# A change to a kernel

A Trainium2 kernel in raw Bass. Each change is traced through the code before it is run; then its result is given, and at the end why.

## The inputs

From the reference program:

~~~python
kernel_name = 'mk_decoder_postln_d1_seqx_r4_5cdad1'
~~~

The reference program's inputs, by name, type and shape:

~~~text
x: float32 [16, 256, 512]
ctx_2048: float32 [16, 256, 512]
L0_xattn_ssm_kernel: float32 [32, 512]
L0_xattn_D: float32 [32]
L0_ffn_router_w: float32 [16, 512]
L0_ffn_router_bias: float32 [16]
L0_ffn_Wu: float32 [16, 512, 256]
L0_ffn_Wg: float32 [16, 512, 256]
L0_ffn_Wd: float32 [16, 256, 512]
L0_ffn_Su: float32 [1, 512, 512]
L0_ffn_Sg: float32 [1, 512, 512]
L0_ffn_Sd: float32 [1, 512, 512]
~~~

## The kernel

This version passes the check below. Parts that the changes do not touch are left out, as marked.

~~~python
from contextlib import ExitStack
import concourse.bass as bass
import concourse.mybir as mybir
F32 = mybir.dt.float32
F32R = mybir.dt.float32r
I32 = mybir.dt.int32
U32 = mybir.dt.uint32
ALU = mybir.AluOpType
ACT = mybir.ActivationFunctionType
AX = mybir.AxisListType
P = 128
EPS = 1e-5
def wait(eng, sem, count):
    if not (isinstance(count, int) and count <= 0):
        eng.wait_ge(sem, count)
# ... lines 16 to 18 left out
def pipelined(eng, n, ring, steps):
    deepest = max(lag for _, lag in steps)
    first = max(1, -(-deepest // ring))
    for k in range(first * ring):
        for step, lag in steps:
            if k >= lag:
                step(k - lag, (k - lag) % ring, (k - lag) // ring)
    with eng.Fori(first, n // ring) as i:
        for k in range(ring):
            for step, lag in steps:
                step(i * ring + (k - lag), (k - lag) % ring, i + (k - lag) // ring)
    for k in range(deepest):
        for step, lag in steps:
            if lag > k:
                t = n + k - lag
                step(t, t % ring, t // ring)
def decoder_layer(nc, x, ctx, conv_kernel, conv_d, router_w, router_b, w_up, w_gate, w_down,
                  s_up, s_gate, s_down, out, phases=9):
    B, N, D = x.shape
    SEG, HD = 128, 32
    NSEG = B * N // SEG
    HALF = SEG // 2
    NC = D // P
    PAIRS = D // (2 * HD)
    SCALE = float(HD) ** -0.5
    H, L = conv_kernel.shape
# ... lines 45 to 47 left out
    NT = B * N // P
# ... lines 49 to 53 left out
    E, TOPK = router_w.shape[0], 2
# ... lines 55 to 59 left out
    GT = 512 // P
    GROUPS = NT // GT
    WC = NC + FC
    WR = 4
    WS = WC * 512
    ZP = 64
    ZR = NX * P // H // ZP
    x_rows = x.rearrange("b n d -> (b n) d")
    x1r = nc.dram_tensor("x1_reversed", (B * N, D), F32).ap()
    krev = nc.dram_tensor("kernel_reversed", (H, KW), F32)
    krev_rows = krev.ap()
    hankel = bass.AP(krev, 0, [[KW, H], [1, P], [1, L]])
    x2r = nc.dram_tensor("x2_rows", (NT * P, D), F32).ap()
    x2s = nc.dram_tensor("x2_with_shared", (NT * P, D), F32).ap()
    xg = nc.dram_tensor("sorted_rows", (NX * P, D), F32).ap()
    yg = nc.dram_tensor("sorted_results", (NX * P, D), F32).ap()
    with ExitStack() as scope:
        def sem(name):
            return scope.enter_context(nc.semaphore(name))
        def keep(name, shape, dt=F32):
            return scope.enter_context(nc.sbuf_tensor(name, shape, dt))
        ps = scope.enter_context(nc.psum_tensor("ps", [P, 8, 512], F32))
# ... lines 82 to 89 stand in the diff
        n_ve = keep("n_ve", [P, 8])
        n_ln = keep("n_ln", [P, 8])
        n_y0 = keep("n_y0", [P, 8])
        n_t = keep("n_t", [P, 8, 2])
        n_rstd = keep("n_rstd", [P, 8])
        n_nb = keep("n_nb", [P, 8])
        p_kern = keep("p_kern", [H, L])
        p_d = keep("p_d", [H, 1])
        p_rev = keep("p_rev", [H, KW])
        r_slot = keep("r_slot", [P, TOPK, NT], U32)
        r_w = keep("r_w", [P, TOPK, NT])
        r_wait = keep("r_wait", [1, NX], I32)
        r_off = keep("r_off", [1, NX], I32)
        r_end = keep("r_end", [1, E + WR], I32)
# ... lines 104 to 109 stand in the diff
        m_sw = e_w[:].rearrange("p two w -> p (two w)").rearrange("p (n c w) -> p n c w", n=3, c=NC)
        a_scope = ExitStack()
        def sba(name, shape, dt=F32):
            return a_scope.enter_context(nc.sbuf_tensor(name, shape, dt))
        AR = 8
        a_x = sba("a_x", [P, AR, D])
# ... lines 116 to 119 left out
        a_x1 = sba("a_x1", [P, 4, D])
# ... lines 121 to 125 left out
        def sbc(name, shape, dt=F32):
            return c_scope.enter_context(nc.sbuf_tensor(name, shape, dt))
        CR = 8
        c_k = sbc("c_k", [P, 4, D])
        c_xr = sbc("c_xr", [P, CR, D])
        c_g = sbc("c_g", [P, 4, L])
        c_gh = sbc("c_gh", [P, 2, L], F32R)
        c_gl = sbc("c_gl", [P, 2, L], F32R)
        c_kT = sbc("c_kT", [P, 2, NC, EXT * B])
        c_qT = sbc("c_qT", [P, 2, NC, EXT * B])
        c_kv = sbc("c_kv", [P, 2, NC, KV])
        c_kvh = sbc("c_kvh", [P, 2, NC, KV], F32R)
        c_kvl = sbc("c_kvl", [P, 2, NC, KV], F32R)
# ... lines 139 to 146 stand in the diff
        def sbm(name, shape, dt=F32):
            return m_scope.enter_context(nc.sbuf_tensor(name, shape, dt))
        sbm("e_ws_first", [P, 2 * WS], F32R)
        m_swh = sbm("m_swh", [P, 3, NC, 512], F32R)
        m_swl = sbm("m_swl", [P, 3, NC, 512], F32R)
        m_x = sbm("m_x", [P, 2, GT, D])
# ... lines 153 to 158 left out
        r_iota = sbm("r_iota", [P, E])
        r_iotat = sbm("r_iotat", [1, NX])
        r_tri = sbm("r_tri", [P, P])
        r_ones = sbm("r_ones", [P, NT * E])
        r_lb, r_m, r_pos, r_tot = (sbm(f"r_t{i}", [P, NT * E]) for i in range(4))
        r_s0 = sbm("r_s0", [P, NT])
        r_e1, r_e2, r_e3, r_e4 = (sbm(f"r_e{i}", [P, E]) for i in range(4))
        r_ei = sbm("r_ei", [P, E], I32)
        m_scope.close()
        e_scope = ExitStack()
        def sbe(name, shape, dt=F32):
            return e_scope.enter_context(nc.sbuf_tensor(name, shape, dt))
        e_ws = sbe("e_ws", [P, WR * 2 * WS], F32R)
        e_xTh = sbe("e_xTh", [P, 2, D], F32R)
        e_xTl = sbe("e_xTl", [P, 2, D], F32R)
# ... lines 174 to 177 left out
        e_y = sbe("e_y", [P, XR, D])
        r_t = sbe("r_t", [P, NT * E])
        r_s1, r_s2, r_s3 = (sbe(f"r_u{i}", [P, NT]) for i in range(3))
        e_scope.close()
# ... lines 182 to 188 stand in the diff
        l_st, l_mv, l_ve = sem("stats_ready"), sem("moments_ready"), sem("variance_eps_ready")
        l_ln, l_y0, l_nt = sem("log_ready"), sem("rstd_guess_ready"), sem("newton_steps")
        l_nm = sem("norm_scales_ready")
        s_held = sem("lone_waits_passed")
# ... lines 193 to 198 left out
        x_in = [sem(f"x_rows_loaded{u}") for u in range(AR)]
        X1_IN = NSEG // AR * 32
        LAST_IN = X1_IN + H // AR * 16
# ... lines 202 to 217 left out
        X2_OUT = NSEG // 4 * 32
# ... lines 219 to 225 left out
        c_z = sem("c_terms_ready")
        c_o = sem("c_fold_done")
        c_ad = sem("c_residual_added")
        c_x2 = sem("c_x2_made")
# ... lines 230 to 237 stand in the diff
        r_sh, r_ex = sem("r_logits_shifted"), sem("r_exp_done")
        r_mk, r_cn, r_cc = sem("r_mask_ready"), sem("r_counts_in_psum"), sem("r_counts_copied")
        r_sl, r_done = sem("r_slots_ready"), sem("r_tables_ready")
        r_sc = [sem(f"rows_sorted{u}") for u in range(2)]
# ... lines 242 to 244 left out
        m_sto = [sem(f"m_rows_stored{u}") for u in range(2)]
# ... lines 246 to 258 left out
        o_in = [sem(f"o_gathered{u}") for u in range(OR)]
        o_a1, o_a2 = sem("o_first_expert_added"), sem("o_second_expert_added")
        o_ym = sem("o_rows_made")
        o_sto = [sem(f"o_stored{u}") for u in range(OG)]
# ... lines 263 to 277 left out
        def _(sp):
# ... lines 279 to 281 left out
            def load(s, u, r):
                wait(sp, a_x1m, s - AR + 1)
                for p, rows in enumerate(halves(x_rows, s)):
                    sp.dma_start(a_x[p * HALF:(p + 1) * HALF, u, :], rows).then_inc(x_in[u], 16)
# ... lines 286 to 289 left out
            def load_constants(s, u, r):
                if isinstance(s, int) and s == 0:
# ... lines 292 to 294 left out
                    sp.dma_start(r_b[:], bass.AP(router_b.tensor, router_b.offset, [[0, P], [1, E]])).then_inc(r_bin, 16)
# ... lines 296 to 302 left out
            for u in range(4):
                sp.wait_ge(x_out[u], 32 * NSEG // 4)
            after_attention(sp)
            def load_head(h, u, r):
# ... lines 307 to 312 left out
                wait(sp, c_x2, h - CR + 1)
                sp.dma_start(c_xr[:, u, :], rows_of_head(x1r, h)).then_inc(x_in[u], 16)
                sp.dma_start(xg.rearrange("(h p r) d -> h p r d", h=H, p=ZP)[bass.ds(h, 1)].rearrange(
                    "o p r d -> (o p) r d"), zeros[:].unsqueeze(1).to_broadcast([ZP, ZR, D])).then_inc(s_fill, 16)
            sp.wait_ge(s_zero, 1)
            def store_x2(h, u, r):
                sp.wait_ge(c_x2, h + 1)
                sp.dma_start(x2r[bass.ds(h * P, P)], c_n[:, u % 4]).then_inc(x_out[u % 4], 16)
            pipelined(sp, H, CR, [(load_head, 0), (store_x2, 7)])
            sp.wait_ge(s_fill, 16 * H)
            for u in range(4):
                sp.wait_ge(x_out[u], X2_OUT + 16 * H // 4)
# ... lines 325 to 327 left out
            def load_group(g, u, r):
                wait(sp, m_sto[u], r * 16)
                sp.dma_start(m_x[:, u], group_rows(x2r, g)).then_inc(m_xs[u], 16)
            def store_group(g, u, r):
                sp.wait_ge(m_ad, (g + 1) * GT)
                sp.dma_start(group_rows(x2s, g), m_x[:, u]).then_inc(m_sto[u], 16)
            load_group(0, 0, 0)
            load_group(1, 1, 0)
            with sp.Fori(1, GROUPS // 2) as i:
# ... lines 337 to 339 left out
            for u in range(2):
                store_group(GROUPS - 2 + u, u, GROUPS // 2 - 1)
            for u in range(2):
                sp.wait_ge(r_sc[u], 16 * TOPK * NT // 2)
# ... lines 344 to 346 left out
            def load_sorted(t, u, r):
                if isinstance(t, int) and t < XR:
                    return
                wait(sp, e_xT, t - XR + 1)
                sp.dma_start(e_x[:, u], xg[bass.ds(t * P, P)]).then_inc(e_xin[u], 16)
# ... lines 352 to 367 stand in the diff
            def rows_T(s, u, r):
                pe.wait_ge(x_in[u], (r + 1) * 32)
                wait(pe, a_xTs, s)
                for c in range(NC):
                    last = nc.tensor.transpose(ps[:, 0, c * P:(c + 1) * P],
                                               a_x[:, u, c * P:(c + 1) * P], ident[:])
                last.then_inc(a_xTp, 1)
            def scores(s, u, r):
# ... lines 376 to 378 left out
                for c in range(NC):
                    for j in (0, 2, 1, 3):
                        par = j % 2
                        g = a_xT[HD * j:HD * (j + 1), u % 2, c, par * HALF:(par + 1) * HALF]
                        last = nc.tensor.matmul(
                            ps[par * HALF:(par + 1) * HALF, bank + j // 2, c * HALF:(c + 1) * HALF],
                            g, g, start=True, stop=True)
                last.then_inc(a_sc, 1)
            def probs_T(s, u, r):
                pe.wait_ge(a_pr, s + 1)
                wait(pe, a_pTs, s)
                for k in range(PAIRS):
                    last = nc.tensor.transpose(ps[:, 5 + k // 4, (k % 4) * P:(k % 4 + 1) * P],
                                               a_bd[:, u % 2, k, :], ident[:])
                last.then_inc(a_pTp, 1)
            def attend(s, u, r):
                pe.wait_ge(a_pTs, s + 1)
                wait(pe, a_ad, s * 2)
                for k in range(PAIRS):
                    f = (k % NC) * P + (k // NC) * 2 * HD
                    last = nc.tensor.matmul(ps[:, 7, f:f + 2 * HD], a_bdT[:, u % 2, k, :], a_x[:, u, f:f + 2 * HD],
                                            start=True, stop=True)
                last.then_inc(a_at, 1)
            pipelined(pe, NSEG, AR, [(rows_T, 0), (probs_T, 3), (scores, 1), (attend, 3)])
            after_attention(pe)
            pe.wait_ge(r_in, 16)
# ... lines 405 to 411 stand in the diff
                last.then_inc(done, 1)
            def context_T(h, u, r):
                pe.wait_ge(ck_in[u % 4], (r * 2 + u // 4 + 1) * 16)
                wait(pe, c_kTs, h * 2)
                wait(pe, c_qTs, (h - 1) * 2)
                rows_of_features(c_k[:, u % 4], 0, c_kTp)
            def query_T(h, u, r):
                pe.wait_ge(x_in[u], X1_IN + (r + 1) * 16)
                pe.wait_ge(c_kTs, H * 2 if isinstance(h, int) and h == H - 1 else (h + 2) * 2)
                wait(pe, c_qTs, h * 2)
                rows_of_features(c_xr[:, u], 0, c_qTp)
            def x2_T(h, u, r):
                pe.wait_ge(c_x2, h + 1)
# ... lines 425 to 437 stand in the diff
                for half, (lo, hi) in enumerate(((0, KV_MID), (KV_MID, KV))):
                    acc = ps[:, 2 + 2 * (c % 2) + half, 0:hi - lo]
                    n = 0
                    for m in range(NC - c):
                        g = slice((c + m) * P, (c + m + 1) * P)
                        for a, b in ((c_gh, c_kvh), (c_gh, c_kvl), (c_gl, c_kvh)):
                            last = nc.tensor.matmul(acc, a[:, u % 2, g], b[:, u % 2, m, lo:hi],
                                                    start=(n == 0), stop=(n == 3 * (NC - c) - 1))
                            n += 1
                last.then_inc(c_y, 1)
            def fold(h, u, c):
# ... lines 449 to 454 left out
                for n, z in enumerate(terms):
                    last = nc.tensor.matmul(acc, z, ident[:], start=(n == 0), stop=(n == len(terms) - 1),
                                            is_transpose=True)
                last.then_inc(c_o, 1)
# ... lines 459 to 476 left out
            def tile_T(j):
                def run(g, u, r):
# ... lines 479 to 482 left out
                    for c in range(NC):
                        last = nc.tensor.transpose(ps[:, j % 2, c * P:(c + 1) * P],
                                                   m_x[:, u, j, c * P:(c + 1) * P], ident[:])
                    last.then_inc(m_xT, 1)
                return run
            def up_gate(g, u, r):
                pe.wait_ge(m_xTld, (g + 1) * GT)
                pe.wait_ge(m_wl, 2)
                for j in range(SC):
                    wait(pe, m_hd, g * SC + (j - 1))
                    for w in range(2):
                        n = 0
                        for c in range(NC):
                            for a, b in ((m_swh, m_xTh), (m_swh, m_xTl), (m_swl, m_xTh)):
                                last = nc.tensor.matmul(ps[:, 4 + 2 * (j % 2) + w, :], a[:, w, c, j * P:(j + 1) * P],
                                                        b[:, c, :], start=(n == 0), stop=(n == 3 * NC - 1))
                                n += 1
                    last.then_inc(m_ug, 1)
            def down(j):
                def run(g, u, r):
# ... lines 503 to 507 left out
                    for c in range(SC):
                        pe.wait_ge(m_hl, g * SC + (c + 1))
                        for a, b in ((m_hTh, m_swh), (m_hTh, m_swl), (m_hTl, m_swh)):
                            last = nc.tensor.matmul(ps[:, 2 + j % 2, :], a[:, c, j * P:(j + 1) * P], b[:, 2, c, :],
                                                    start=(n == 0), stop=(n == 3 * SC - 1))
                            n += 1
                    last.then_inc(m_y, 1)
# ... lines 515 to 518 left out
            def hidden_T(t, u, r):
                pe.wait_ge(e_hd, t + 1)
                wait(pe, e_hTld, t - 1)
                for c in range(FC):
                    last = nc.tensor.transpose(ps[:, 4 + u % 2, c * P:(c + 1) * P],
                                               e_h[:, u % 2, c * P:(c + 1) * P], ident[:])
                last.then_inc(e_hT, 1)
            def sorted_T(t, u, r):
                pe.wait_ge(e_xin[u], (r + 1) * 16)
                wait(pe, e_xTld, t - 1)
                for c in range(NC):
                    last = nc.tensor.transpose(ps[:, u % 2, c * P:(c + 1) * P],
                                               e_x[:, u, c * P:(c + 1) * P], ident[:])
                last.then_inc(e_xT, 1)
            def product(bank, high, low, off, row0, rows):
                n = 0
                for c in range(rows):
                    wh = e_ws[:, bass.ds(off + (row0 + c) * 512, 512)]
                    wl = e_ws[:, bass.ds(off + WS + (row0 + c) * 512, 512)]
                    for a, b in ((high, wh), (high, wl), (low, wh)):
                        last = nc.tensor.matmul(bank, a[:, c * P:(c + 1) * P], b,
# ... lines 540 to 542 left out
            def sorted_up_gate(t, u, r):
                ready = pe.value_load(r_wait[0:1, bass.ds(t, 1)], min_val=1, max_val=E)
# ... lines 545 to 558 left out
        def _(act):
# ... lines 560 to 569 left out
            def copy_probsT(s, u, r):
                act.wait_ge(a_pTp, s + 1)
                wait(act, a_at, s - 1)
                nc.scalar.activation(a_bdT[:, u % 2].rearrange("p k t -> p (k t)"),
                                     ps[:, 5:7, :].rearrange("p b t -> p (b t)"), ACT.Copy).then_inc(a_pTs, 1)
            def rstd_guess(s, u, r):
                act.wait_ge(l_ve, s + 1)
                nc.scalar.activation(n_ln[:, u:u + 1], n_ve[:, u:u + 1], ACT.Ln).then_inc(l_ln, 1)
                act.wait_ge(l_ln, s + 1)
                nc.scalar.activation(n_y0[:, u:u + 1], n_ln[:, u:u + 1], ACT.Exp, scale=-0.5
                                     ).then_inc(l_y0, 1)
            def normalise(s, u, r):
                act.wait_ge(l_nm, s + 1)
                wait(act, x_out[u % 4], r * 64 + u // 4 * 32)
                nc.scalar.activation(a_x1[:, u % 4, ::-1], a_x[:, u, :], ACT.Identity,
                                     bias=n_nb[:, u:u + 1], scale=n_rstd[:, u:u + 1]
                                     ).then_inc(a_x1m, 1)
            pipelined(act, NSEG, AR, [(copy_xT, 0), (copy_probsT, 3), (exp, 1), (rstd_guess, 4), (normalise, 5)])
            after_attention(act)
            def copy_T(bank, dst, u, ready, done, h):
                act.wait_ge(ready, h + 1)
                src = ps[:, bank, :].rearrange("p (c w) -> p c w", w=W)
# ... lines 592 to 598 stand in the diff
            def copy_q(h, u, r):
                wait(act, c_z, (h - 1) * 4)
                copy_T(0, c_qT, u, c_qTp, c_qTs, h)
            def g_high(h, u, r):
                act.wait_ge(cg_in[u % 4], (r * 2 + u // 4 + 1) * 16)
                wait(act, c_y, (h - 1) * 4)
                nc.scalar.activation(c_gh[:, u % 2], c_g[:, u % 4], ACT.Copy).then_inc(c_ghd, 1)
            def kv_high(h, u, r):
                act.wait_ge(c_kvd, h + 1)
                wait(act, c_y, (h - 1) * 4)
                nc.scalar.activation(c_kvh[:, u % 2], c_kv[:, u % 2], ACT.Copy).then_inc(c_kvhd, 1)
            def c_guess(h, u, r):
                act.wait_ge(l_ve, NSEG + h + 1)
                nc.scalar.activation(n_ln[:, u:u + 1], n_ve[:, u:u + 1], ACT.Ln).then_inc(l_ln, 1)
                act.wait_ge(l_ln, NSEG + h + 1)
                nc.scalar.activation(n_y0[:, u:u + 1], n_ln[:, u:u + 1], ACT.Exp, scale=-0.5).then_inc(l_y0, 1)
            def c_normalise(h, u, r):
                act.wait_ge(l_nm, NSEG + h + 1)
                wait(act, r_xT, h - 3)
# ... lines 618 to 632 stand in the diff
                nc.scalar.activation(m_swh[:, n], m_sw[:, n], ACT.Copy).then_inc(m_wh, 1)
            shared_high(0)
            act.wait_ge(r_sh, 1)
            nc.scalar.activation(r_q[:], r_q[:], ACT.Exp).then_inc(r_ex, 1)
# ... lines 637 to 639 left out
            def group_high(g, u, r):
                for j in range(GT):
                    act.wait_ge(m_xT, g * GT + (j + 1))
                    nc.scalar.activation(m_xTh[:, :, j * P:(j + 1) * P],
                                         ps[:, j % 2, :].rearrange("p (c t) -> p c t", c=NC), ACT.Copy
                                         ).then_inc(m_xThd, 1)
            def silu(g, u, r):
                for j in range(SC):
# ... lines 648 to 651 left out
                    nc.scalar.activation(m_hTh[:, j], m_h[:, j % 2], ACT.Copy).then_inc(m_hh, 1)
            pipelined(act, GROUPS, 2, [(silu, 1), (group_high, 0)])
            after_shared(act)
            def sorted_high(t, u, r):
                act.wait_ge(e_xT, t + 1)
                wait(act, e_ug, t - 1)
                nc.scalar.activation(e_xTh[:, u % 2], ps[:, u % 2, :], ACT.Copy).then_inc(e_xThd, 1)
# ... lines 659 to 662 left out
            def hidden_high(t, u, r):
                act.wait_ge(e_hT, t + 1)
                wait(act, e_yp, t - 1)
                nc.scalar.activation(e_hTh[:, u % 2], ps[:, 4 + u % 2, 0:F], ACT.Copy).then_inc(e_hThd, 1)
            def copy_result(t, u, r):
                act.wait_ge(e_yp, t + 1)
                wait(act, e_sto[u], r * 16)
                nc.scalar.activation(e_y[:, u], ps[:, 6 + u % 2, :], ACT.Copy).then_inc(e_yc, 1)
# ... lines 671 to 673 left out
            def o_guess(g, u, r):
                act.wait_ge(l_ve, NSEG + NT + g + 1)
                at = slice(u * OG, (u + 1) * OG)
                nc.scalar.activation(n_ln[:, at], n_ve[:, at], ACT.Ln).then_inc(l_ln, 1)
                act.wait_ge(l_ln, NSEG + NT + g + 1)
                nc.scalar.activation(n_y0[:, at], n_ln[:, at], ACT.Exp, scale=-0.5).then_inc(l_y0, 1)
            def o_normalise(g, u, r):
                act.wait_ge(l_nm, NSEG + NT + g + 1)
                for j in range(OG):
                    v = u * OG + j
                    wait(act, o_sto[j], g * 16)
                    nc.scalar.activation(o_y[:, j], o_s[:, v], ACT.Identity,
                                         bias=n_nb[:, v:v + 1], scale=n_rstd[:, v:v + 1]).then_inc(o_ym, 1)
            def o_store(g, u, r):
                for j in range(OG):
                    act.wait_ge(o_ym, g * OG + (j + 1))
# ... lines 690 to 692 left out
            for j in range(OG):
                act.wait_ge(o_sto[j], 16 * NT // OG)
        @block.vector
        def _(dve):
# ... lines 697 to 710 left out
            def softmax_sum(s, u, r):
                dve.wait_ge(a_ex, s + 1)
                nc.vector.tensor_reduce(a_sum[:, u % 4], a_e[:, u % 4], AX.X, ALU.add).then_inc(a_sm, 1)
# ... lines 714 to 716 left out
                nc.vector.tensor_tensor(a_rcp[:, u % 4], a_sum[:, u % 4].unsqueeze(2).to_broadcast([P, PAIRS, 2]),
                                        parity[:].unsqueeze(1).to_broadcast([P, PAIRS, 2]), ALU.mult).then_inc(a_rcm, 1)
            def residual(s, u, r):
                dve.wait_ge(a_at, s + 1)
                for p in range(2):
                    rows = slice(p * HALF, (p + 1) * HALF)
                    xv = a_x[rows, u].rearrange("t (k w f) -> t k w f", w=2, f=HD)[:, :, p]
                    ov = ps[rows, 7].rearrange("t (k w f) -> t k w f", w=2, f=HD)[:, :, p]
                    nc.vector.tensor_tensor(xv, ov, xv, ALU.add).then_inc(a_ad, 1)
# ... lines 726 to 728 left out
                nc.vector.bn_aggr(n_mv[:, u], n_st[:, u]).then_inc(l_mv, 1)
                dve.wait_ge(l_mv, s + 1)
                nc.vector.tensor_scalar(n_ve[:, u:u + 1], n_mv[:, u, 1:2], EPS, None, ALU.add).then_inc(l_ve, 1)
            pipelined(dve, NSEG, AR, [(softmax_sum, 2), (softmax_shift, 1), (residual, 3)])
            dve.wait_ge(s_kin, 32)
            nc.vector.memset(p_rev[:, L:KW], 0.0).then_inc(s_rev0, 1)
            nc.vector.tensor_copy(p_rev[:, 0:L], p_kern[:, ::-1]).then_inc(s_rev, 1)
            dve.wait_ge(s_rev, 1)
            nc.vector.tensor_tensor(p_rev[:, L - 1:L], p_rev[:, L - 1:L], p_d[:], ALU.add).then_inc(s_revd, 1)
# ... lines 738 to 748 stand in the diff
                q, za, zb = c_qT[:, u % 2, c], c_za[:, c], c_zb[:, c]
                def query(channel, shift, count):
                    return bass.AP(q.tensor, q.offset + channel * B, [list(q.ap[0]), [shift * B, count], [1, W]])
                for half, (d0, d1) in enumerate(((0, 2), (2, 4))):
                    bank = ps[:, 2 + 2 * (c % 2) + half]
                    y = bank[:, 0:2 * W].rearrange("p (d w) -> p d w", w=W)
                    nc.vector.tensor_tensor(za[:, d0:d1], y, query(d0, 1, 2), ALU.mult)
                    if half == 0:
                        nc.vector.tensor_tensor(
                            za[:, ND - 1].rearrange("p (two w) -> p two w", two=2),
                            bank[:, KV_FAR:KV_MID].unsqueeze(1).to_broadcast([P, 2, W // 2]),
                            q[:, DH // 2 * B:EXT * B].rearrange("p (two w) -> p two w", two=2), ALU.mult)
                    for d in range(max(d0, 1), d1):
                        for a0, a1 in ((0, DH - d), (DH - d, DH)):
                            to = (a0 + d) % DH * B
                            last = nc.vector.tensor_tensor(zb[:, d - 1, to:to + (a1 - a0) * B],
                                                           y[:, d - d0, a0 * B:a1 * B], q[:, a0 * B:a1 * B], ALU.mult)
                last.then_inc(c_z, 1)
            def terms_first(h, u, r):
# ... lines 768 to 770 left out
            def terms_rest(h, u, r):
                terms(h, u, 2)
                terms(h, u, 3)
            def c_residual(h, u, r):
                dve.wait_ge(c_o, (h + 1) * 4)
                nc.vector.tensor_tensor(c_xr[:, u], ps[:, 6 + u % 2], c_xr[:, u], ALU.add).then_inc(c_ad, 1)
                dve.wait_ge(c_ad, h + 1)
                nc.vector.bn_stats(n_st[:, u], c_xr[:, u]).then_inc(l_st, 1)
                hold(dve, l_st, NSEG + h + 1, s_held)
                nc.vector.bn_aggr(n_mv[:, u], n_st[:, u]).then_inc(l_mv, 1)
                dve.wait_ge(l_mv, NSEG + h + 1)
                nc.vector.tensor_scalar(n_ve[:, u:u + 1], n_mv[:, u, 1:2], EPS, None, ALU.add).then_inc(l_ve, 1)
            def kv_low(h, u, r):
                dve.wait_ge(c_kvhd, h + 1)
# ... lines 785 to 791 stand in the diff
                steps[0] += 1
                ins.then_inc(r_ch, 1)
                dve.wait_ge(r_ch, steps[0])
            def by_expert(t):
                return t.rearrange("p (t e) -> p t e", e=E)
            def over_experts(t):
                return t.unsqueeze(2).to_broadcast([P, NT, E])
            def over_tiles(t):
                return t.unsqueeze(1).to_broadcast([P, NT, E])
            l3, lb3, q3, o13, o23, pos3, t3 = (by_expert(t[:]) for t in (r_l, r_lb, r_q, r_o1, r_o2, r_pos, r_t))
            V = nc.vector
            dve.wait_ge(r_lc, NT)
# ... lines 804 to 807 left out
            step(V.tensor_tensor(lb3, l3, over_tiles(r_b[:]), ALU.add))
            for o3, prior in ((o13, None), (o23, o13)):
                if prior is not None:
                    step(V.scalar_tensor_tensor(lb3, prior, -3e38, lb3, ALU.mult, ALU.add))
# ... lines 812 to 816 left out
            V.tensor_tensor(r_m[:], r_o1[:], r_o2[:], ALU.add).then_inc(r_mk, 1)
            tot = r_tot[:].rearrange("p (e t) -> p e t", e=E)
            before = r_lb[:].rearrange("p (e t) -> p e t", e=E)
            def expert_sizes():
                dve.wait_ge(r_cn, 2)
                V.tensor_copy(r_pos[:], ps[:, 2, :]).then_inc(r_cc, 1)
                V.tensor_copy(tot, ps[:, 3, :].rearrange("p (t e) -> p e t", e=E)).then_inc(r_cc, 1)
# ... lines 824 to 830 left out
            def token_slots():
# ... lines 832 to 837 left out
                for k, o3 in enumerate((o13, o23)):
                    step(V.tensor_tensor(lb3, pos3, o3, ALU.mult))
                    step(V.tensor_reduce(r_s0[:], lb3, AX.X, ALU.add))
                    last = V.tensor_copy(r_slot[:, k], r_s0[:])
                    last.then_inc(r_sl, 1)
                    dve.wait_ge(r_sl, k + 1)
            def tile_tables():
# ... lines 845 to 854 left out
                step(V.tensor_scalar(r_wait[:], r_tot[0:1, 0:NX], 1.0, None, ALU.add))
                step(V.memset(r_end[0:1, 0:WR], 0))
                V.tensor_copy(r_end[0:1, WR:E + WR], r_e2[0:1, :]).then_inc(r_done, 1)
# ... lines 858 to 875 left out
            def add_shared(j):
                def run(g, u, r):
# ... lines 878 to 880 left out
                    nc.vector.tensor_tensor(m_x[:, u, j], ps[:, 2 + j % 2, :], m_x[:, u, j], ALU.add).then_inc(m_ad, 1)
# ... lines 882 to 889 left out
            step(V.tensor_tensor(q3, q3, over_experts(r_s1[:]), ALU.mult))
            step(V.tensor_tensor(t3, q3, o13, ALU.mult))
            step(V.tensor_reduce(r_s1[:], t3, AX.X, ALU.add))
            step(V.tensor_tensor(t3, q3, o23, ALU.mult))
            step(V.tensor_reduce(r_s2[:], t3, AX.X, ALU.add))
            step(V.tensor_tensor(r_s3[:], r_s1[:], r_s2[:], ALU.add))
            step(V.reciprocal(r_s3[:], r_s3[:]))
            step(V.tensor_tensor(r_w[:, 0], r_s1[:], r_s3[:], ALU.mult))
            step(V.tensor_tensor(r_w[:, 1], r_s2[:], r_s3[:], ALU.mult))
            def sorted_low(t, u, r):
                dve.wait_ge(e_xThd, t + 1)
                low(e_xTl[:, u % 2], ps[:, u % 2, :], e_xTh[:, u % 2]).then_inc(e_xTld, 1)
            def sorted_hidden(t, u, r):
                dve.wait_ge(e_sd, t + 1)
                wait(dve, e_hT, t - 1)
                nc.vector.tensor_tensor(e_h[:, u % 2], e_s[:, u % 2], ps[:, 2 + u % 2, F:2 * F], ALU.mult
                                        ).then_inc(e_hd, 1)
            def hidden_low(t, u, r):
                dve.wait_ge(e_hThd, t + 1)
# ... lines 909 to 922 stand in the diff
                    nc.vector.scalar_tensor_tensor(o_s[:, v], o_g[:, v, 1], r_w[:, 1, bass.ds(t, 1)], o_s[:, v],
                                                   ALU.mult, ALU.add).then_inc(o_a2, 1)
# ... lines 925 to 930 stand in the diff
                dve.wait_ge(l_mv, NSEG + NT + (g + 1) * OG)
# ... lines 932 to 937 stand in the diff
            nc.gpsimd.memset(one[:], 1.0).then_inc(s_one, 1)
            pool.wait_ge(s_ident0, 1)
            nc.gpsimd.affine_select(out=ident[:], in_=ident[:], compare_op=ALU.not_equal, fill=1.0, base=0,
                                    pattern=[[-1, P]], channel_multiplier=1).then_inc(s_ident, 1)
            def spread_probs(s, u, r):
# ... lines 943 to 945 left out
                nc.gpsimd.tensor_tensor(
                    a_bd[:, u % 2].rearrange("p k (two t) -> p k two t", two=2),
                    bass.AP(e.tensor, e.offset, [list(e.ap[0]), [HALF, PAIRS], [0, 2], [1, HALF]]),
                    rcp.unsqueeze(3).to_broadcast([P, PAIRS, 2, HALF]), ALU.mult).then_inc(a_pr, 1)
            def newton(v, t):
                y0, ve = n_y0[:, v:v + 1], n_ve[:, v:v + 1]
                pool.wait_ge(l_y0, t + 1)
                nc.gpsimd.tensor_tensor(n_t[:, v, 0:1], y0, y0, ALU.mult).then_inc(l_nt, 1)
                hold(pool, l_nt, t * 3 + 1, s_held)
                nc.gpsimd.tensor_scalar(n_t[:, v, 1:2], n_t[:, v, 0:1], ve, -0.5, ALU.mult, ALU.mult).then_inc(l_nt, 1)
                hold(pool, l_nt, t * 3 + 2, s_held)
                nc.gpsimd.tensor_scalar(n_rstd[:, v:v + 1], n_t[:, v, 1:2], 1.5, y0, ALU.add, ALU.mult).then_inc(l_nt, 1)
                hold(pool, l_nt, t * 3 + 3, s_held)
                nc.gpsimd.tensor_scalar(n_nb[:, v:v + 1], n_mv[:, v, 0:1], n_rstd[:, v:v + 1], -1.0,
                                        ALU.mult, ALU.mult).then_inc(l_nm, 1)
# ... lines 961 to 1003 left out
            def load_weights(e, u):
                wait(pool, e_wld, e - 1)
                w = e_w[:, u % 2].rearrange("p (c n) -> p c n", n=512)
                for lo, src in ((0, w_up), (F, w_gate)):
                    pool.dma_start(w[:, 0:NC, lo:lo + F],
                                   src[bass.ds(e, 1)].rearrange("o (c p) n -> p (o c) n", p=P)).then_inc(e_win[u % 2], 16)
                pool.dma_start(w[:, NC:WC], w_down[bass.ds(e, 1)].rearrange("o (c p) n -> p (o c) n", p=P)
                               ).then_inc(e_win[u % 2], 16)
            def split_weights(e, u, loads):
# ... lines 1013 to 1016 left out
                at = u * 2 * WS
                high = e_ws[:, at:at + WS]
                nc.gpsimd.tensor_tensor(high, e_w[:, u % 2], one[:].to_broadcast([P, WS]), ALU.mult).then_inc(e_whd, 1)
# ... lines 1020 to 1030 left out
            for e in range(1, WR):
                if e == WR - 1:
                    for u in range(2):
                        pool.wait_ge(m_sto[u], 16 * GROUPS // 2)
                split_weights(e, e, e // 2 + 1)
                load_weights(e + 2, e)
            with pool.Fori(1, E // WR - 1) as i:
# ... lines 1038 to 1040 left out
            for u in range(WR):
                e = E - WR + u
                split_weights(e, u, e // 2 + 1)
                if e + 2 < E:
                    load_weights(e + 2, u)
            after_experts(pool)
            def gather(t):
                if t >= OR:
                    pool.wait_ge(o_a2, t - OR + 1)
                for k in range(TOPK):
                    nc.gpsimd.indirect_dma_start(
# ... lines 1052 to 1078 stand in the diff
def kernel(**inputs):
    import numpy as _np
    import concourse.bacc as _bacc
    from concourse import mybir as _mybir
    from concourse.bass_utils import run_bass_kernel_spmd as _run
    nc = _bacc.Bacc("TRN2", target_bir_lowering=False, num_devices=1)
    arrays, args = {}, []
    for name in _INS:
        a = _np.ascontiguousarray(inputs[name])
        arrays[f"in_{name}"] = a
        args.append(nc.dram_tensor(f"in_{name}", a.shape, _mybir.dt.from_np(a.dtype), kind="ExternalInput").ap())
    args.append(nc.dram_tensor("out_0", _OUT[0], _mybir.dt.from_np(_np.dtype(_OUT[1])), kind="ExternalOutput").ap())
# ... lines 1091 to 1093 left out
~~~

## The check

Each version is built for the chip and then run in the instruction-level simulator with its race detector on. The run must end, and the outputs must be finite and agree with the reference within bounds. A version can fail by a data race, a semaphore race, a deadlock, NaN or inf, wrong values, a read of memory that it has not written, or a refusal by the build. The simulator fills memory that was never written with NaN and refuses most reads of bytes that still belong to an earlier tile.

## Change 1, to the kernel above

~~~diff
--- before.py
+++ after.py
@@ -82,8 +82,7 @@
         ident = keep("ident", [P, P])
         one = keep("one", [P, 1])
         r_rw = keep("r_rw", [E, D])
-        r_rwh = keep("r_rwh", [P, NC * E], F32R)
-        r_rwl = keep("r_rwl", [P, NC * E], F32R)
+        r_rwT = keep("r_rwT", [P, NC * E])
         r_b = keep("r_b", [P, E])
         n_st = keep("n_st", [P, 8, 6])
         n_mv = keep("n_mv", [P, 8, 2])
@@ -104,6 +103,7 @@
         e_w = keep("e_w", [P, 2, WS])
         XR = 4
         e_x = keep("e_x", [P, XR, D])
+        o_b = keep("o_b", [P, 4, D])
         r_l, r_q, r_o1, r_o2 = (keep(f"r_v{i}", [P, NT * E]) for i in range(4))
         parity = keep("parity", [P, 2])
         assert 2 * WS == 3 * NC * 512
@@ -139,8 +139,7 @@
         c_za = sbc("c_za", [P, NC, ND, W])
         c_zb = sbc("c_zb", [P, NC, ND - 2, W])
         c_n = sbc("c_n", [P, 4, D])
-        c_nTh = sbc("c_nTh", [P, D], F32R)
-        c_nTl = sbc("c_nTl", [P, D], F32R)
+        c_nT = sbc("c_nT", [P, 2, D])
         zeros = sbc("zeros", [ZP, D])
         c_scope.close()
         m_scope = ExitStack()
@@ -182,7 +181,6 @@
         o_scope = ExitStack()
         OR, OG = 8, 4
         o_g = o_scope.enter_context(nc.sbuf_tensor("o_g", [P, OR, TOPK, D], F32))
-        o_b = o_scope.enter_context(nc.sbuf_tensor("o_b", [P, OR, D], F32))
         o_s = o_scope.enter_context(nc.sbuf_tensor("o_s", [P, OR, D], F32))
         o_y = o_scope.enter_context(nc.sbuf_tensor("o_y", [P, OG, D], F32))
         o_scope.close()
@@ -230,8 +228,8 @@
         s_zero, s_fill = sem("zeros_made"), sem("sorted_rows_zeroed")
         r_in, r_bin = sem("r_weights_loaded"), sem("r_bias_loaded")
         r_con, r_con0 = sem("r_constants_made"), sem("r_ones_made")
-        r_wT, r_wTh, r_wTl = sem("r_weightsT_in_psum"), sem("r_weightsT_high"), sem("r_weightsT_low")
-        r_xT, r_xTh, r_xTl = sem("r_rowsT_in_psum"), sem("r_rowsT_high"), sem("r_rowsT_low")
+        r_wT, r_wTs = sem("r_weightsT_in_psum"), sem("r_weightsT_copied")
+        r_xT, r_xTs = sem("r_rowsT_in_psum"), sem("r_rowsT_copied")
         r_lg = sem("r_logits_ready")
         r_ch = sem("r_routing_steps")
         r_lc = sem("r_logits_copied")
@@ -352,16 +350,22 @@
             def store_sorted(t, u, r):
                 sp.wait_ge(e_yc, t + 1)
                 sp.dma_start(yg[bass.ds(t * P, P)], e_y[:, u]).then_inc(e_sto[u], 16)
+            def load_base(t, u, r):
+                wait(sp, o_a1, t - 3)
+                sp.dma_start(o_b[:, u % 4], x2s[bass.ds(t * P, P)]).then_inc(x_in[u], 16)
+            for u in range(2):
+                sp.wait_ge(m_sto[u], 16 * GROUPS // 2)
+            for t in range(4):
+                load_base(t, t, 0)
             pipelined(sp, NX, XR, [(load_sorted, 0), (store_sorted, 5)])
             for u in range(XR):
                 sp.wait_ge(e_sto[u], 16 * NX // XR)
-            for u in range(2):
-                sp.wait_ge(m_sto[u], 16 * GROUPS // 2)
             after_experts(sp)
-            def load_base(t, u, r):
-                wait(sp, o_a1, t - OR + 1)
-                sp.dma_start(o_b[:, u], x2s[bass.ds(t * P, P)]).then_inc(x_in[u], 16)
-            pipelined(sp, NT, OR, [(load_base, 0)])
+            for t in range(4, OR):
+                load_base(t, t, 0)
+            with sp.Fori(1, NT // OR) as i:
+                for u in range(OR):
+                    load_base(i * OR + u, u, i)
         @block.tensor
         def _(pe):
             pe.wait_ge(s_ident, 1)
@@ -405,7 +409,7 @@
             for c in range(NC):
                 last = nc.tensor.transpose(ps[:, 1, c * E:(c + 1) * E], r_rw[:, c * P:(c + 1) * P], ident[0:E, 0:E])
             last.then_inc(r_wT, 1)
-            pe.wait_ge(r_wTl, 1)
+            pe.wait_ge(r_wTs, 1)
             def rows_of_features(src, bank, done):
                 for c in range(NC):
                     last = nc.tensor.transpose(ps[:, bank, c * P:(c + 1) * P], src[:, c * P:(c + 1) * P], ident[:])
@@ -425,13 +429,10 @@
                 wait(pe, r_lc, h)
                 rows_of_features(c_n[:, u % 4], 1, r_xT)
             def logits(h, u, r):
-                pe.wait_ge(r_xTl, h + 1)
-                n = 0
+                pe.wait_ge(r_xTs, h + 1)
                 for c in range(NC):
-                    x, w = slice(c * P, (c + 1) * P), slice(c * E, (c + 1) * E)
-                    for a, b in ((c_nTh, r_rwh), (c_nTh, r_rwl), (c_nTl, r_rwh)):
-                        last = nc.tensor.matmul(ps[:, 1, 0:E], a[:, x], b[:, w], start=(n == 0), stop=(n == 3 * NC - 1))
-                        n += 1
+                    last = nc.tensor.matmul(ps[:, 1, 0:E], c_nT[:, u % 2, c * P:(c + 1) * P], r_rwT[:, c * E:(c + 1) * E],
+                                            start=(c == 0), stop=(c == NC - 1))
                 last.then_inc(r_lg, 1)
             def conv(h, u, c):
                 wait(pe, c_z, h * 4 + (c - 1))
@@ -592,7 +593,7 @@
                 nc.scalar.activation(dst[:, u % 2, :, 0:W], src, ACT.Copy).then_inc(done, 1)
                 nc.scalar.activation(dst[:, u % 2, :, W:EXT * B], src[:, :, 0:EXT * B - W], ACT.Copy).then_inc(done, 1)
             act.wait_ge(r_wT, 1)
-            nc.scalar.activation(r_rwh[:], ps[:, 1, 0:NC * E], ACT.Copy).then_inc(r_wTh, 1)
+            nc.scalar.activation(r_rwT[:], ps[:, 1, 0:NC * E], ACT.Copy).then_inc(r_wTs, 1)
             def copy_k(h, u, r):
                 wait(act, c_kvd, h - 1)
                 copy_T(0, c_kT, u, c_kTp, c_kTs, h)
@@ -618,15 +619,15 @@
                 act.wait_ge(x_out[u % 4], X2_OUT + (r * 2 + u // 4) * 16)
                 nc.scalar.activation(c_n[:, u % 4], c_xr[:, u, ::-1], ACT.Identity,
                                      bias=n_nb[:, u:u + 1], scale=n_rstd[:, u:u + 1]).then_inc(c_x2, 1)
-            def router_high(h, u, r):
+            def copy_x2T(h, u, r):
                 act.wait_ge(r_xT, h + 1)
-                wait(act, r_lg, h)
-                nc.scalar.activation(c_nTh[:], ps[:, 1, :], ACT.Copy).then_inc(r_xTh, 1)
+                wait(act, r_lg, h - 1)
+                nc.scalar.activation(c_nT[:, u % 2], ps[:, 1, :], ACT.Copy).then_inc(r_xTs, 1)
             def copy_logits(h, u, r):
                 act.wait_ge(r_lg, h + 1)
                 nc.scalar.activation(r_l[:, bass.ds(h * E, E)], ps[:, 1, 0:E], ACT.Copy).then_inc(r_lc, 1)
             pipelined(act, H, CR, [(copy_logits, 7), (copy_k, 0), (kv_high, 1), (g_high, 1), (c_guess, 4),
-                                    (router_high, 6), (copy_q, 1), (c_normalise, 5)])
+                                    (copy_x2T, 6), (copy_q, 1), (c_normalise, 5)])
             after_conv(act)
             def shared_high(n):
                 act.wait_ge(m_win[n], 16)
@@ -738,11 +739,6 @@
             after_attention(dve)
             def low(dst, bank, high):
                 return nc.vector.tensor_tensor(dst, bank, high.bitcast(F32), ALU.subtract)
-            dve.wait_ge(r_wTh, 1)
-            low(r_rwl[:], ps[:, 1, 0:NC * E], r_rwh[:]).then_inc(r_wTl, 1)
-            def router_low(h, u, r):
-                dve.wait_ge(r_xTh, h + 1)
-                low(c_nTl[:], ps[:, 1, :], c_nTh[:]).then_inc(r_xTl, 1)
             def terms(h, u, c):
                 dve.wait_ge(c_y, h * 4 + (c + 1))
                 wait(dve, c_o, (h - 1) * 4 + (c + 1))
@@ -785,7 +781,7 @@
                 wait(dve, c_y, (h - 1) * 4)
                 nc.vector.tensor_tensor(c_kvl[:, u % 2], c_kv[:, u % 2], c_kvh[:, u % 2].bitcast(F32), ALU.subtract
                                         ).then_inc(c_kvld, 1)
-            pipelined(dve, H, CR, [(kv_low, 1), (terms_first, 2), (c_residual, 3), (router_low, 6), (terms_rest, 2)])
+            pipelined(dve, H, CR, [(kv_low, 1), (terms_first, 2), (c_residual, 3), (terms_rest, 2)])
             after_conv(dve)
             steps = [0]
             def step(ins):
@@ -909,14 +905,28 @@
                 low(e_hTl[:, u % 2], ps[:, 4 + u % 2, 0:F], e_hTh[:, u % 2]).then_inc(e_hTld, 1)
             pipelined(dve, NX, XR, [(sorted_low, 0), (sorted_hidden, 1), (hidden_low, 2)])
             after_experts(dve)
+            def newton_group(g, u):
+                at = slice(u * OG, (u + 1) * OG)
+                y0, ve, y1, y2 = n_y0[:, at], n_ve[:, at], n_t[:, at, 0], n_t[:, at, 1]
+                before, done = (NSEG + NT) * 3 + g * 5, [0]
+                def step(ins):
+                    done[0] += 1
+                    ins.then_inc(l_nt, 1)
+                    dve.wait_ge(l_nt, before + done[0])
+                dve.wait_ge(l_y0, NSEG + NT + g + 1)
+                step(V.tensor_tensor(y1, y0, y0, ALU.mult))
+                step(V.tensor_tensor(y1, y1, ve, ALU.mult))
+                step(V.tensor_scalar(y2, y1, -0.5, 1.5, ALU.mult, ALU.add))
+                step(V.tensor_tensor(n_rstd[:, at], y2, y0, ALU.mult))
+                step(V.tensor_tensor(y1, n_mv[:, at, 0], n_rstd[:, at], ALU.mult))
+                V.tensor_scalar(n_nb[:, at], y1, -1.0, None, ALU.mult).then_inc(l_nm, 1)
             def combine(g, u, r):
-                wait(dve, l_nm, NSEG + NT + g - 1)
                 wait(dve, o_ym, (g - 1) * OG)
                 tiles = [(u * OG + j, g * OG + j) for j in range(OG)]
                 for v, t in tiles:
                     dve.wait_ge(x_in[v], LAST_IN + (r + 1) * 16)
                     dve.wait_ge(o_in[v], (r + 1) * 32)
-                    nc.vector.scalar_tensor_tensor(o_s[:, v], o_g[:, v, 0], r_w[:, 0, bass.ds(t, 1)], o_b[:, v],
+                    nc.vector.scalar_tensor_tensor(o_s[:, v], o_g[:, v, 0], r_w[:, 0, bass.ds(t, 1)], o_b[:, v % 4],
                                                    ALU.mult, ALU.add).then_inc(o_a1, 1)
                 for v, t in tiles:
                     dve.wait_ge(o_a1, t + 1)
@@ -925,6 +935,8 @@
                 for v, t in tiles:
                     dve.wait_ge(o_a2, t + 1)
                     nc.vector.bn_stats(n_st[:, v], o_s[:, v]).then_inc(l_st, 1)
+                if not (isinstance(g, int) and g == 0):
+                    newton_group(g - 1, 1 - u)
                 for v, t in tiles:
                     hold(dve, l_st, NSEG + NT + t + 1, s_held)
                     nc.vector.bn_aggr(n_mv[:, v], n_st[:, v]).then_inc(l_mv, 1)
@@ -932,6 +944,7 @@
                 at = slice(u * OG, (u + 1) * OG)
                 nc.vector.tensor_scalar(n_ve[:, at], n_mv[:, at, 1], EPS, None, ALU.add).then_inc(l_ve, 1)
             pipelined(dve, NT // OG, 2, [(combine, 0)])
+            newton_group(NT // OG - 1, 1)
         @block.gpsimd
         def _(pool):
             nc.gpsimd.memset(ident[:], 0.0).then_inc(s_ident0, 1)
@@ -1052,27 +1065,8 @@
                         out=o_g[:, t % OR, k, :], out_offset=None,
                         in_=yg, in_offset=bass.IndirectOffsetOnAxis(ap=r_slot[:, k, t:t + 1], axis=0)
                     ).then_inc(o_in[t % OR], 16)
-            def newton_group(g):
-                at = slice(g % 2 * OG, (g % 2 + 1) * OG)
-                y0, ve, y1, y2 = n_y0[:, at], n_ve[:, at], n_t[:, at, 0], n_t[:, at, 1]
-                done = [(NSEG + NT) * 3 + g * 5]
-                def step(ins):
-                    done[0] += 1
-                    ins.then_inc(l_nt, 1)
-                    pool.wait_ge(l_nt, done[0])
-                pool.wait_ge(l_y0, NSEG + NT + g + 1)
-                step(nc.gpsimd.tensor_tensor(y1, y0, y0, ALU.mult))
-                step(nc.gpsimd.tensor_tensor(y1, y1, ve, ALU.mult))
-                step(nc.gpsimd.tensor_scalar(y2, y1, -0.5, 1.5, ALU.mult, ALU.add))
-                step(nc.gpsimd.tensor_tensor(n_rstd[:, at], y2, y0, ALU.mult))
-                step(nc.gpsimd.tensor_tensor(y1, n_mv[:, at, 0], n_rstd[:, at], ALU.mult))
-                nc.gpsimd.tensor_scalar(n_nb[:, at], y1, -1.0, None, ALU.mult).then_inc(l_nm, 1)
             for t in range(NT):
                 gather(t)
-                if t % OG == 1 and t > 2 * OG:
-                    newton_group(t // OG - 2)
-            for g in (NT // OG - 2, NT // OG - 1):
-                newton_group(g)
 _INS = ['x', 'ctx_2048', 'L0_xattn_ssm_kernel', 'L0_xattn_D', 'L0_ffn_router_w', 'L0_ffn_router_bias',
         'L0_ffn_Wu', 'L0_ffn_Wg', 'L0_ffn_Wd', 'L0_ffn_Su', 'L0_ffn_Sg', 'L0_ffn_Sd']
 _OUT = ((16, 256, 512), 'float32')
~~~

### Trace

1. The diff, in order.
- `r_rwh`/`r_rwl` (F32R) become one F32 `r_rwT`.
- `o_b` moves from the o scope with 8 slots to a `keep` with 4.
- `c_nTh`/`c_nTl` become `c_nT` [P, 2, D] F32.
- Semaphores `r_wTh/r_wTl` become `r_wTs`, and `r_xTh/r_xTl` become `r_xTs`.
- SP: `load_base` 0..3 is issued before the expert loop, the rest after it. The `m_sto` wait moves up.
- PE: plain fp32 logits in bank 1.
- ACT: copies into `r_rwT` and `c_nT`.
- DVE: `router_low` and the weight low part go. `newton_group` arrives, and the `l_nm` wait in `combine` goes.
- Pool: `newton_group` goes.

2. Constants. B=16, N=256, D=512 give NSEG=32, NT=32, NC=4. `x2r` holds NT*P rows and is stored at `h*P`, so H=32. `ps[:, 2, :]` is copied into `r_pos` of NT*E, so E=16. `2 * WS == 3 * NC * 512` gives WS=3072. GROUPS=8. LAST_IN = 4*32 + 4*16 = 192.

3. Does SBUF still fit? `keep` grows by 8192 - 256 = 7936 bytes per partition. Keep is near 58,400 bytes (`e_w` 24,576, `e_x` 8192, `o_b` 8192, `r_v` 8192, the rest about 9.2 KB, with p_rev near 2.5 KB). The e scope is 98,304 + 8192 + 8192 + 2048 + 384 plus four left-out lines, near 125,300. The c scope, with widths inferred from its slices, is near 139,300. The m scope prints 3*24,576 + 16,384 + about 11,600. Its left-out operands, inferred from use (`m_xTh/l`, `m_hTh/l`, `m_h` and a sibling), add about 41,000, for 142,700. The deepest total is near 201,100, against about 212,992 usable by the Trainium skill's SBUF page. The left-out lines keep this an estimate, but about 11 KB remains. The o scope shrinks to 57,344 and stays inside the 98,304 of `e_ws`. All scopes shift equally, so overlays such as `e_ws_first` on `e_ws` keep their relative place.

4. Router weights. PE transposes into bank 1 and increments `r_wT`. ACT waits for 1, writes `r_rwT` from `ps[:, 1, 0:64]` and increments `r_wTs`. `pe.wait_ge(r_wTs, 1)` precedes everything later on PE, including the first logits and the next bank 1 write. DVE no longer reads that bank here. Closed.

5. Router rows. For h=0, `x2_T` fills bank 1, `copy_x2T` waits `r_xT` 1 and writes slot 0, and `logits` waits `r_xTs` 1 before overwriting columns 0..15 of bank 1. `copy_logits(0)` waits `r_lg` 1. `x2_T(1)` waits `r_lc` 1, so bank 1 is free. For h=2, slot 0 is rewritten after `r_lg >= 1`, when logits(0) has read it. For h=31 the wait is 30 and logits(29) was the last reader of slot 1. Both operands are F32, the output is 16 fp32 columns of one bank, and `start=(c == 0)` opens the only group in it. Four products cover all of D. Precision is no worse than the three-term split.

6. Does the ACT order still advance? In trip k, `copy_logits(k-7)` needs logits(k-7), whose input `copy_x2T(k-7)` was made in trip k-1. Then `copy_x2T(k-6)` needs `x2_T(k-6)`, which needs `r_lc >= k-6`, given by that first step. The left-out PE list previously had to wait for a DVE step as well, so its condition only became easier. No cycle.

7. The early base loads. SP waits `m_sto[u] >= 64` for both u. Stores of groups 6 and 7 were already issued by SP, so the wait ends and all of `x2s` has landed. Loads 0..3 write `o_b` slots 0..3, which no scope overlays. Could their increments on `x_in` meet an old wait? The last old wait is query_T's at 192. SP already passed all `x_out` stores, which depend on those rows. Closed.

8. The 4-slot ring. Loads 4..7 wait `o_a1 >= 1..4`. Load 4 overwrites slot 0 after tile 0 has read it. In the loop, t=8 waits 5 (tile 4 read slot 0), and t=31 waits 28 (tile 27 read slot 3). Combine reads `o_b[:, v % 4]` with v = t % 8, the same slot. Its waits are 192+16*(r+1) on `x_in[t % 8]`: 208 for t=0..7, 224 for t=8, 256 for t=31. One semaphore never has two loads in flight, since load t+8 needs tile t+4 finished. Is there a deadlock when combine(g) waits for load 4g+3? That load needs tile 4g-1, in combine(g-1). Closed.

9. Newton counts on DVE. Pool's single-column steps leave `l_nt` at 64*3 = 192. Each was held before its `l_nm` increment, and the conv phase consumed those. newton_group(0) waits 193..197, group 1 waits 198..202, group 7 waits 228..232. Python trips run combine(0), combine(1), then `Fori(1, 4)` runs g=2..7. combine(1) calls (0, 0), combine(2) calls (1, 1), combine(7) calls (6, 0), and the tail calls (7, 1). Parity agrees. Only DVE increments `l_nt` by then, and `V` is bound earlier in that block.

10. Does Newton deadlock with ACT? newton(g-1) inside combine(g) waits `l_y0 >= 64+g`, given by o_guess(g-1), which needs only the `l_ve` at the end of combine(g-1). combine(g) waits `o_ym >= 4(g-1)`, i.e. o_normalise(g-2), which needs newton(g-2), run inside combine(g-1). The ACT step list is left out. With guess at lag 0 and normalise at lag 1, in either order, each need lies earlier. The same `o_ym` wait already forbade a later normalise after the guess. The tail newton(7) releases the last normalise. No cycle.

11. Reuse after dropping the `l_nm` wait. combine(g) rewrites `n_mv` and `n_ve` of group g-2. newton(g-2) read them in steps 2 and 5, both followed by DVE waits on `l_nt`. ACT's Ln of `n_ve` finished before its `l_y0`, which newton awaited. `n_rstd` and `n_nb`, written for group g-1, were last read by o_normalise(g-3), covered by `o_ym >= 4(g-1)`. The final unwaited `n_nb` write reads `y1`. The next writer of that `y1` slot is two groups on, behind an `o_ym` that implies its `l_nm`. ACT rewrites `n_y0` for g after `l_ve` of combine(g), later than newton(g-2).

12. Same-engine reads: the vector page warns that program order does not make a read-after-write safe without a wait. Every step in `newton_group` waits before the next dependent one. bn_stats still reaches bn_aggr through `hold(dve, l_st, ...)`. All operands are [P, 4] fp32 in SBUF from partition 0, legal for VectorE.

13. Pool now only gathers. `o_in`, `o_a2` and slot t % 8 are unchanged, and its `o_a2` waits no longer sit behind Newton. No wait is left without an increment.

14. Weighing. No fault stands. The riskiest new access is the load into the four-slot `o_b`, closed by `wait(sp, o_a1, t - 3)`. Next is the dropped `l_nm` wait, closed by the `l_nt` waits and `o_ym`. Left-out allocations and the ACT step list leave a small residue. The forecast is a pass.

Verdict before the run: it passes the check (chance of passing: 91 in 100).

### Result

The version passed the check.

## Why change 1 passed

A near version failed with a data race:

~~~text
RaceCondition: Single-core race (core 0)
WRITE(o_b) without proper synchronization with prior op WRITE(o_b) that updates x_rows_loaded4 to 256, but this WRITE only waited on x_rows_loaded4 >= 240. Both are SDMA packets (numbered per (queue, engine) ring, over the whole run, in the order their producers registered them): prior is packets on HWDGE queue of SP (qSPDynamicHW) engines 0,1,2,3,4,5,6,7,8,9,10,11,12,13,14,15 (#500 on engine 0); current is packets on HWDGE queue of SP (qSPDynamicHW) engines 0,1,2,3,4,5,6,7,8,9,10,11,12,13,14,15 (#504 on engine 0): same ring (engine 0), but no packet from #500 up to (not including) #504 carrie [cut]
[cut]
~~~

From that version to this one:

~~~diff
--- before.py
+++ after.py
@@ -352,20 +352,19 @@
                 sp.dma_start(yg[bass.ds(t * P, P)], e_y[:, u]).then_inc(e_sto[u], 16)
             def load_base(t, u, r):
-                if isinstance(t, int) and t < 4 and base_loads:
-                    return
                 wait(sp, o_a1, t - 3)
                 sp.dma_start(o_b[:, u % 4], x2s[bass.ds(t * P, P)]).then_inc(x_in[u], 16)
             for u in range(2):
                 sp.wait_ge(m_sto[u], 16 * GROUPS // 2)
-            base_loads = []
             for t in range(4):
                 load_base(t, t, 0)
-            base_loads.append(4)
             pipelined(sp, NX, XR, [(load_sorted, 0), (store_sorted, 5)])
             for u in range(XR):
                 sp.wait_ge(e_sto[u], 16 * NX // XR)
             after_experts(sp)
-            pipelined(sp, NT, OR, [(load_base, 0)])
-            pipelined(sp, NT, OR, [(load_base, 0)])
+            for t in range(4, OR):
+                load_base(t, t, 0)
+            with sp.Fori(1, NT // OR) as i:
+                for u in range(OR):
+                    load_base(i * OR + u, u, i)
         @block.tensor
         def _(pe):
~~~

The early base loads were the easiest place to break it. `o_b` has four slots for 32 tiles, and only `wait(sp, o_a1, t - 3)` stops a load from overwriting a tile still in use. The wait works if each tile is loaded once, in rising order: the load of tile t then waits until tile t-4, the slot's last user, has been added. This version issues tiles 0 to 3, then 4 to 7, then `sp.Fori(1, NT // OR)` gives 8 to 31.

The near version ran `pipelined(sp, NT, OR, [(load_base, 0)])` twice, so tiles 4 to 31 were loaded twice. The first pass takes `x_rows_loaded4` to 192 + 4*16 = 256 with tile 28, in slot 0. The next slot 0 write is likely the second pass's tile 4. It waits only for `o_a1 >= 1`, already met. SP's strongest earlier wait, `o_a1 >= 28` for tile 31, implies tile 20's wait at 240, not tile 28's at 256. That fits ">= 240" against "updates x_rows_loaded4 to 256".

The deciding rule is in the message and in the Trainium skill's DMA page: sharing a queue or engine does not order a DMA's write after an earlier DMA's write, and a wait for the first one's completion semaphore does.

The trace in hindsight. The forecast was right. Step 8 decided it: it traced the waits 1 to 4, 5 and 28, and noted that a load of tile t+8 needs tile t+4 finished. It took for granted that each tile is loaded once, which the printed loops show. Recounted: 192 for `LAST_IN`, 208 to 256 on `x_in`, 193 to 232 on `l_nt`, 7936 bytes of growth.

Step 3 estimated left-out allocations, and step 10 guessed the lags of `o_guess` and `o_normalise`; step 6 also touched a left-out PE list. The pass settles that the build found space and that the simulated run ended. It does not confirm the byte totals or the lags, and it proves nothing about a chip, which was not run.

To carry over. When a prefetch into a ring is moved ahead of a loop, list every load the remaining loops still issue, and check that each tile is loaded once and that its wait covers the previous write and read of the same slot. Two loads on one queue do not order their writes.
